# A change to a kernel

A Trainium2 kernel in raw Bass. Each change is traced through the code before it is run; then its result is given, and at the end why.

## The inputs

From the reference program:

~~~python
kernel_name = 'mk_conv_seq_d2_conv_nchw96_d1e003'
~~~

The reference program's inputs, by name, type and shape:

~~~text
x: float32 [16, 96, 64, 64]
L0_conv_fc1_w: float32 [96, 96]
L0_conv_fc1_b: float32 [96]
L0_conv_fc1_s: float32 [96]
L0_conv_fc1_t: float32 [96]
L0_conv_ew: float32 [192, 192]
L0_conv_eb: float32 [192]
L0_conv_es: float32 [192]
L0_conv_et: float32 [192]
L0_conv_fc2_w: float32 [96, 192]
L0_conv_fc2_b: float32 [96]
L0_conv_fc2_s: float32 [96]
L0_conv_fc2_t: float32 [96]
L1_conv_w1: float32 [576, 96]
L1_conv_g1: float32 [576]
L1_conv_b1: float32 [576]
L1_conv_m1: float32 [576]
L1_conv_v1: float32 [576]
L1_conv_wd: float32 [576, 1, 3, 3]
L1_conv_gd: float32 [576]
L1_conv_bd: float32 [576]
L1_conv_md: float32 [576]
L1_conv_vd: float32 [576]
L1_conv_w2: float32 [96, 576]
L1_conv_g2: float32 [96]
L1_conv_b2: float32 [96]
L1_conv_m2: float32 [96]
L1_conv_v2: float32 [96]
~~~

## The kernel

This version passes the check below. Parts that the changes do not touch are left out, as marked.

~~~python
import concourse.bass as bass
from concourse import mybir
from contextlib import ExitStack
B, C, H, W = 16, 96, 64, 64
WS = 8
NODES = WS * WS
O = 2 * C
KN = 8
HID = 576
FULL, HALF = HID // 128, HID % 128
PAIRS = (H // WS) * (W // WS) // 2
CHUNKS = H // WS
PPC = PAIRS // CHUNKS
CW = WS * W
STRIP = 16
STRIPS = H // STRIP
SLOTS = PAIRS // STRIPS
TAPS = 9
MISC = 3
PADW = W + 2
ONE128 = 128
NPAIRS, NSTRIPS = B * PAIRS, B * STRIPS
def valid(v, n):
    return not isinstance(v, int) or 0 <= v < n
FC1_AT = {5: (0, 7), 6: (1, 0), 13: (1, 1), 14: (1, 2), 21: (1, 3), 22: (1, 4), 29: (1, 5), 30: (1, 6)}
SSQ_AT = {2: (0, 5), 3: (0, 6), 6: (0, 7), 10: (1, 0), 18: (1, 1), 19: (1, 2), 22: (1, 3), 26: (1, 4)}
FC1_FIRST = {16: (1, 0), 17: (1, 1), 19: (1, 2), 20: (1, 3), 22: (1, 4), 29: (1, 5), 30: (1, 6)}
SSQ_FIRST = {17: (1, 0), 18: (1, 1), 20: (1, 2), 22: (1, 3), 26: (1, 4)}
NORMS_AT = 7
INV_AT = {8: 0}
ROWS_AT = 9
XN_AT = {11: 0, 12: 1, 13: 2, 14: 3}
W1_AT = {-1: [(0, 0), (0, 1), (0, 2)], 0: [(1, 0)], 1: [(1, 1), (1, 2)], 2: [(2, 0), (2, 1), (2, 2)],
         3: [(3, 0), (3, 1), (3, 2)], 4: [(4, 0), (4, 2)]}
KEEP_AT = {-2: (0, 1), 2: (2, 3)}
UPPER_AT, LOWER_AT = {3: FULL}, {5: FULL}
TAP0_AT = {}
TAP0_LATE = {0: [0], 1: [1], 3: [2], 4: [3], 5: [4]}
RELU2_AT = {6: [0], 7: [1], 10: [2, 4], 11: [3]}
W2_AT = {12: 0, 14: 1, 15: 2, 16: 3}
TAP_COUNTS = [3, 4, 4, 4, 5, 5, 5, 4, 2]
PRODUCT_AT = {0: 0, 1: 1, 6: 2, 7: 3}
SUM_AT = {5: (0,), 6: (1,), 9: (2,), 10: (3,)}
SELF_AT = {2: 'self_half', 3: 'self_full', 4: 'self_half', 5: 'self_full'}
ORDER = ('ssq', 'fc1', 'inv', 'self_full', 'self_half', 'fc2', 'w1', 'w2')
ADD_AT = {o + 1: q for o, q in W2_AT.items() if q % 2 == 1}
STORE_AT = {o + 3: q for o, q in W2_AT.items() if q % 2 == 1}
FIRST = [(g, k) for k in range(1, TAPS - 1) for g in (0, 1)]
SECOND = [(2, 1), (3, 1), (2, 2), (3, 2), (4, 1), (2, 3), (3, 3), (4, 2), (2, 4), (4, 3), (3, 4), (2, 5), (4, 4), (3, 5),
          (2, 6), (4, 5), (3, 6), (2, 7), (4, 6), (3, 7), (4, 7), (4, 8)]
TAP_AT = {2 + n: (FIRST + SECOND)[sum(TAP_COUNTS[:n]):sum(TAP_COUNTS[:n + 1])]
          for n in range(len(TAP_COUNTS))}
def w1_slot(gr, m):
    return next(o for o, parts in W1_AT.items() if (gr, m) in parts)
def w1_last(t, gr):
    return (gr, 2 if t == 0 else 1 if gr < FULL else 0)
def due_in(table, b, p):
    found = []
    for o in sorted(table, reverse=True):
        if (p - o) % SLOTS == 0:
            k = (p - o) // SLOTS - 2
            if valid(STRIPS * b + k, NSTRIPS):
                found.append((o, k % STRIPS, STRIPS * b + k, table[o]))
    return found
def misc_jobs(b, p):
    jobs = []
    half = p // 16
    bi = b + half
    c0 = 4 if half == 0 else 0
    q = p % 16
    first = isinstance(b, int) and b < 0
    for kind, table in (("ssq", SSQ_FIRST if first else SSQ_AT), ("fc1", FC1_FIRST if first else FC1_AT)):
        if p in table:
            ahead, c = table[p]
            if valid(b + ahead, B):
                jobs.append((kind, b + ahead, c))
    if q in INV_AT and valid(bi, B):
        jobs.append(("inv", bi, c0 + INV_AT[q]))
    if p % SLOTS in SELF_AT and valid(b, B):
        jobs.append((SELF_AT[p % SLOTS], b, p // PPC))
    if p % 4 == 1:
        bc, c = (b, (p - 5) // 4) if p >= 5 else (b - 1, CHUNKS - 1)
        if valid(bc, B):
            jobs.append(("fc2", bc, c))
    for _, t, s, fours in due_in(W2_AT, b, p):
        jobs.append(("w2", t, s, fours))
    for _, t, s, parts in due_in(W1_AT, b, p):
        jobs += [("w1", t, s, part) for part in parts if part[1] < 2 or t == 0]
    jobs.sort(key=lambda job: ORDER.index(job[0]))
    return jobs
PART_STARTS = (0.25, 0.5, 0.75)
def part_of(jobs, part):
    return [k for k in range(len(jobs)) if sum(k >= f * len(jobs) for f in PART_STARTS) == part]
def jobs_in(b, upto=PAIRS):
    return sum(len(misc_jobs(b, p)) for p in range(16 if b < 0 else 0, upto))
PER_IMAGE = jobs_in(1)
BEFORE = {-1: 0, 0: jobs_in(-1)}
# ... lines 98 to 101 left out
def jobs_before(b):
    return BEFORE[b] if isinstance(b, int) else BEFORE[1] + (b - 1) * PER_IMAGE
def job_at(b, p, kind, which):
    n = 0
    for pp in range(16 if isinstance(b, int) and b < 0 else 0, PAIRS):
        for j in misc_jobs(b, pp):
            n += 1
            if pp == p and j[0] == kind and j[-1] == which:
                return jobs_before(b) + n
    raise AssertionError((b, p, kind, which))
def bank_of(b, p, k):
    if not isinstance(b, int):
        b = 1
    return (jobs_in(b, p) + k) % MISC
def bank_free(b, p, k):
    if not isinstance(b, int):
        b = 1
    i = jobs_in(b, p) + k
    if i >= MISC:
        return MISC
    backs = []
    for n in [] if b < 0 else [jobs_in(0), jobs_in(1)] if b == 1 else [jobs_in(b - 1)]:
        backs += [i + n - j for j in range(n) if j % MISC == i % MISC][-1:]
    return min(backs, default=i + 1)
def when(b, p, ago):
    p -= ago
    return (b, p) if p >= 0 else (b - 1, p + PAIRS)
def tap_number(s, g, k):
    return s * len(FIRST + SECOND) + (FIRST + SECOND).index((g, k)) + 1
def last_tap(s, g):
    return tap_number(s, g, TAPS - 2 if g < FULL else TAPS - 1)
def sums_of(g, start, n):
    return slice(g * STRIP * W + start, g * STRIP * W + start + n)
def rows_of(g, first, end):
    return slice((STRIP + 2) * g + first, (STRIP + 2) * g + end)
def due(count):
    return not isinstance(count, int) or count > 0
def build(nc, x, p97, p128, rows97, consts, consts128, consts16, out):
    f32, f16, u32 = mybir.dt.float32, mybir.dt.float16, mybir.dt.uint32
    ALU, ACT, AX = mybir.AluOpType, mybir.ActivationFunctionType, mybir.AxisListType
    ctx = ExitStack()
    with ctx:
        def sb(name, shape, dt=f32):
            return ctx.enter_context(nc.sbuf_tensor(name, shape, dt))
        def pb(name, shape):
            return ctx.enter_context(nc.psum_tensor(name, shape, f32))
        def sem(name):
            return ctx.enter_context(nc.semaphore(name))
        w97 = sb("w97", [C + 1, P97])
# ... lines 151 to 164 left out
        def col97(k):
            return w97[0:C, k:k + 1]
        fc1T = w97[0:C, 0:C]
        w1T = w97[0:C, C:C + HID]
# ... lines 169 to 171 left out
        wd = w128[:, 9 * C:9 * C + 45].rearrange("p (g k) -> p g k", g=5)
# ... lines 173 to 181 left out
        LK = c16[:, 256:256 + KN * 128].rearrange("p (k m) -> p k m", k=KN)
# ... lines 183 to 192 left out
        rows_dram = nc.dram_tensor("rows_dram", [2, 4 * CW], f32, kind="Internal").ap()
# ... lines 194 to 198 left out
        VU = sb("VU", [128, 2, 2, O])
        MV = sb("MV", [128, 2, 2, KN * NODES])
        onehots = sb("onehots", [128, KN * NODES])
        nodesVU = sb("nodesVU", [128, 2, O])
        g = sb("g", [128, 2, 3, NODES, KN])
        gself = sb("gself", [128, 2, PPC, 3, NODES])
        gflat = g[:, 0].rearrange("p c n k -> p (c n k)")
        c16f = gflat[:, 0:C16]
        r97 = g[0:C + 1, 1].rearrange("p c n k -> p (c n k)")[:, 0:3 * O]
        hid = sb("hid", [128, 2, PPC, 3, NODES])
        x1 = sb("x1", [C, H, W])
        hpad = sb("hpad", [128, FULL * (STRIP + 2) + STRIP // 2 + 2, PADW])
        acc = sb("acc", [128, 2, (2 * FULL + 1) * STRIP * W // 2])
        tapped = sb("tapped", [128, FULL, STRIP * W])
        res = sb("res", [C, 2, CW])
        pmisc = [pb(f"pmisc{k}", [128, 512]) for k in range(MISC)]
# ... lines 215 to 218 left out
        pg = [pb(f"pg{k}", [128, 512]) for k in range(2)]
        w97_load, param_load, consts_ready, bn_sqrt_in, bn_sqrt_out = (sem(n) for n in (
            "w97_load", "param_load", "consts_ready", "bn_sqrt_in", "bn_sqrt_out"))
        dve_setup, act_setup = sem("dve_setup"), sem("act_setup")
        xin_load = [sem(f"xin_load{k}") for k in range(2)]
        x1_sum = [sem(f"x1_sum{k}") for k in range(4)]
        out_sum = [sem(f"out_sum{k}") for k in range(2)]
        store_done = [sem(f"store_done{k}") for k in range(2)]
        misc_ready, misc_evac = sem("misc_ready"), sem("misc_evac")
        ysq_ready, pool_step, inv_ready, rows_stored, rows_loaded, xn_ready = (sem(n) for n in (
            "ysq_ready", "pool_step", "inv_ready", "rows_stored", "rows_loaded", "xn_ready"))
        xs_ready = sem("xs_ready")
        score_ready, top8_ready, idx_ready, a_ready, feat_ready = (sem(n) for n in (
            "score_ready", "top8_ready", "idx_ready", "a_ready", "feat_ready"))
        featT_ready, featT_evac, onehot_in, onehot_ready = (sem(n) for n in (
            "featT_ready", "featT_evac", "onehot_in", "onehot_ready"))
        onehot_moved, vu_moved = sem("onehot_moved"), sem("vu_moved")
        vu_ready, vu_evac, gather_ready, gelu_done, chunk_ready = (sem(n) for n in (
            "vu_ready", "vu_evac", "gather_ready", "gelu_done", "chunk_ready"))
        kept, kept_half = sem("kept"), sem("kept_half")
        product_done = sem("product_done")
        tap_sum = [sem(f"tap_sum{k}") for k in range(FULL)]
        sp_passed, pool_passed, dve_passed = sem("sp_passed"), sem("pool_passed"), sem("dve_passed")
        hid_ready, tap0_done, tap_done, relu_done = (sem(n) for n in (
            "hid_ready", "tap0_done", "tap_done", "relu_done"))
        block = ctx.enter_context(nc.Block())
        def image_loop(eng, image, tail):
            image(-1, 16, PAIRS)
            image(0, 0, PAIRS)
            with eng.Fori(1, B - 2, 2) as b:
                image(b, 0, PAIRS)
                image(b + 1, 0, PAIRS)
            image(B - 1, 0, PAIRS)
            image(B, 0, tail)
        @block.sync
        def _(sp):
            xv = x.rearrange("b c row col -> b c (row col)")
            ov = out.rearrange("b c row col -> b c (row col)")
            def load_half(b, h):
                sp.dma_start(xin[:, h, :], xv[b, :, h * 4 * CW:(h + 1) * 4 * CW]).then_inc(xin_load[h], 16)
# ... lines 259 to 266 left out
            def store_norms(b, p, bi, h):
                fb, fp = when(b, p, ROWS_AT - 8)
                sp.wait_ge(misc_evac, job_at(fb, fp, "inv", 4 * h))
                sp.sem_inc(sp_passed, 1)
                sp.dma_start(rows_dram.rearrange("k (r n) -> (k r) n", n=128), norm_rows[:, :]).then_inc(rows_stored, 16)
            def broadcast_norms(bi, h):
                n = 2 * bi + h
                sp.wait_ge(rows_stored, 16 * (n + 1))
                sp.sem_inc(sp_passed, 1)
                if due(count := 4 * n):
                    sp.wait_ge(xn_ready, count)
                sp.sem_inc(sp_passed, 1)
                rows = invb[:, :, :].rearrange("p c n -> p (c n)")
                sp.dma_start(rows[0:C, :], rows_dram[0:1, :].to_broadcast([C, 4 * CW])).then_inc(rows_loaded, 16)
                sp.dma_start(rows[C:C + 1, :], rows_dram[1:2, :]).then_inc(rows_loaded, 16)
            def move_tables(P, p):
                if due(count := 3 * P - 3):
                    sp.wait_ge(gather_ready, count)
                sp.sem_inc(sp_passed, 1)
                if due(count := P + 1):
                    sp.wait_ge(vu_evac, count)
                sp.sem_inc(sp_passed, 1)
                for k in range(2):
                    for w in range(2):
                        sp.dma_start(VU[64 * k:64 * k + 64, p % 2, w, :], nodesVU[64 * w:64 * w + 64, k, :]).then_inc(vu_moved, 16)
            def move_onehots(P, p):
                if due(count := P + 1):
                    sp.wait_ge(onehot_ready, count)
                sp.sem_inc(sp_passed, 1)
                for w in range(2):
                    sp.dma_start(MV[0:64, p % 2, w, :], onehots[64 * w:64 * w + 64, :]).then_inc(onehot_moved, 16)
            def image(b, p0, p1):
                for p in range(p0, p1):
                    P = PAIRS * b + p
# ... lines 301 to 314 left out
                    for o, t, s, gr in due_in(UPPER_AT, b, p):
# ... lines 316 to 318 left out
                        if t == 0:
                            sp.dma_start(hpad[0:64, (STRIP + 2) * gr + 0, 1:W + 1], zrow[0:64, :]).then_inc(kept_half, 16)
                        else:
                            sp.dma_start(hpad[0:64, rows_of(gr, 0, 2), :], hpad[64:128, rows_of(gr, 8, 10), :]).then_inc(kept_half, 16)
                    for o, t, s, gr in due_in(LOWER_AT, b, p):
                        fb, fp = when(b, p, o - w1_slot(gr, 0))
                        sp.wait_ge(misc_evac, job_at(fb, fp, "w1", (gr, 0)))
                        sp.sem_inc(sp_passed, 1)
                        sp.dma_start(hpad[64:128, rows_of(gr, 0, 2), :], hpad[0:64, rows_of(gr, 8, 10), :]).then_inc(kept_half, 16)
                    for o, t, s, q in due_in(STORE_AT, b, p):
                        sp.wait_ge(out_sum[q // 2], 16 * (s + 1))
                        sp.sem_inc(sp_passed, 1)
                        c = 2 * t + q // 2
                        bs = b if p - o >= 2 * SLOTS else b - 1
# ... lines 333 to 335 left out
            for k in range(2):
                sp.wait_ge(store_done[k], 16 * NSTRIPS)
        @block.gpsimd
        def _(pool):
            pool.wait_ge(consts_ready, 2)
            xv = x.rearrange("b c row col -> b c (row col)")
            x1v = x1[:, :, :].rearrange("c row col -> c (row col)")
            def add_input(b, p, bc, c):
                pool.wait_ge(misc_evac, job_at(b, p, "fc2", c))
                pool.sem_inc(pool_passed, 1)
                nc.gpsimd.dma_start(x1v[:, c * CW:(c + 1) * CW], xv[bc, :, c * CW:(c + 1) * CW],
                                    accum_op=ALU.add).then_inc(x1_sum[c % 4], 16)
            def keep(t, s, gr):
                if due(count := last_tap(s - 1, gr)):
                    pool.wait_ge(tap_done, count)
                pool.sem_inc(pool_passed, 1)
                if due(count := FULL * (s - 1) + gr + 1):
                    pool.wait_ge(product_done, count)
                pool.sem_inc(pool_passed, 1)
                if t == 0:
                    nc.gpsimd.tensor_copy(hpad[:, (STRIP + 2) * gr + 0, 1:W + 1], zrow[:, :]).then_inc(kept, 1)
                else:
                    nc.gpsimd.tensor_copy(hpad[:, rows_of(gr, 0, 2), :], hpad[:, rows_of(gr, STRIP, STRIP + 2), :]).then_inc(kept, 1)
            def add_product(t, s, gr):
                pool.wait_ge(product_done, FULL * s + gr + 1)
                pool.sem_inc(pool_passed, 1)
                pool.wait_ge(tap_done, last_tap(s, gr))
                pool.sem_inc(pool_passed, 1)
                nc.gpsimd.dma_start(acc[:, t % 2, sums_of(gr, 0, STRIP * W)], tapped[:, gr, :],
                                    accum_op=ALU.add).then_inc(tap_sum[gr], 16)
            def add_x1(b, p, o, t, s, q):
                fb, fp = when(b, p, 1)
                pool.wait_ge(misc_evac, job_at(fb, fp, "w2", q))
                pool.sem_inc(pool_passed, 1)
                c = 2 * t + q // 2
                nc.gpsimd.dma_start(res[:, q // 2, :], x1v[:, c * CW:(c + 1) * CW],
                                    accum_op=ALU.add).then_inc(out_sum[q // 2], 16)
            def inverse_norms(b, p, bi, h):
                n = 2 * bi + h
                fb, fp = when(b, p, 1)
                if due(count := job_at(fb, fp, "ssq", 4 * h + 3)):
                    pool.wait_ge(misc_evac, count)
                if due(count := 32 * n):
                    pool.wait_ge(rows_loaded, count)
                pool.sem_inc(pool_passed, 1)
                inv = norms[:, 0, :]
                nc.gpsimd.tensor_scalar(clamped[:, :], ssq[:, :], 1e-24, None, ALU.max).then_inc(pool_step, 1)
                pool.wait_ge(pool_step, 4 * n + 1)
                nc.gpsimd.tensor_tensor(inv, clamped[:, :], expo[:, 0:1].to_broadcast([128, 4 * PPC]),
                                        ALU.pow).then_inc(pool_step, 1)
                pool.wait_ge(pool_step, 4 * n + 2)
                nc.gpsimd.tensor_tensor(sqn[:, 0, :], ssq[:, :], inv, ALU.mult).then_inc(pool_step, 1)
                pool.wait_ge(pool_step, 4 * n + 3)
                nc.gpsimd.tensor_tensor(sqn[:, 1, :], sqn[:, 0, :], inv, ALU.mult).then_inc(pool_step, 1)
                pool.wait_ge(pool_step, 4 * n + 4)
                pool.sem_inc(pool_passed, 1)
                nc.gpsimd.tensor_scalar(norms[:, 1, :], sqn[:, 1, :], -0.5, None, ALU.mult).then_inc(inv_ready, 1)
            def stationary_copy(bi, c):
                pool.wait_ge(xn_ready, CHUNKS * bi + c + 1)
                if due(count := PPC * (CHUNKS * bi + c - 3)):
                    pool.wait_ge(score_ready, count)
                pool.sem_inc(pool_passed, 1)
                nc.gpsimd.tensor_copy(xs[0:C, c % 4, :], xn[0:C, c % 4, :]).then_inc(xs_ready, 1)
            def image(b, p0, p1):
                for p in range(p0, p1):
                    h = 1 if p < 16 else 0
                    bi = b if h else b + 1
                    if p % 16 == NORMS_AT and valid(bi, B):
                        inverse_norms(b, p, bi, h)
                    for o, t, s, groups in due_in(KEEP_AT, b, p):
                        for gr in groups:
                            keep(t, s, gr)
                    for o, t, s, groups in due_in(SUM_AT, b, p):
                        for gr in groups:
                            add_product(t, s, gr)
                    for o, t, s, q in due_in(ADD_AT, b, p):
                        add_x1(b, p, o, t, s, q)
                    if p % 16 in XN_AT and valid(bi, B):
                        stationary_copy(bi, 4 * h + XN_AT[p % 16])
                    if p % 4 == 1:
                        bc, c = (b, (p - 5) // 4) if p >= 5 else (b - 1, CHUNKS - 1)
                        if valid(bc, B):
                            add_input(b, p, bc, c)
            image_loop(pool, image, TAIL)
        @block.tensor
        def _(pe):
            def shared_job(b, p, k, job):
                n = jobs_before(b) + jobs_in(b if isinstance(b, int) else 1, p) + k
                if due(count := n - bank_free(b, p, k) + 1):
                    pe.wait_ge(misc_evac, count)
                ps = pmisc[bank_of(b, p, k)]
                kind = job[0]
                if kind == "fc1":
                    bi, c = job[1:]
                    if c % 4 == 0:
                        if due(count := 16 * (bi + 1)):
                            pe.wait_ge(xin_load[c // 4], count)
                    last = nc.tensor.matmul(ps[0:C, :], fc1T, xin[:, c // 4, (c % 4) * CW:(c % 4 + 1) * CW],
                                            start=True, stop=True)
                elif kind == "ssq":
                    bi, c = job[1:]
                    if due(count := CHUNKS * bi + c + 1):
                        pe.wait_ge(ysq_ready, count)
                    for j in range(PPC):
                        last = nc.tensor.matmul(ps[:, j:j + 1], ysq[:, c % 2, j * 128:(j + 1) * 128], ones[:, :],
                                                start=True, stop=True)
                elif kind == "inv":
                    bi, c = job[1:]
                    pe.wait_ge(inv_ready, 2 * bi + c // 4 + 1)
# ... lines 445 to 486 left out
                else:
# ... lines 488 to 495 left out
                    last = nc.tensor.matmul(ps[0:C, 0:4 * W], w2T[:, FULL + q // 2, :],
                                            acc[:, par, sums_of(FULL, (q % 2) * 4 * W, 4 * W)],
                                            start=False, stop=True)
                last.then_inc(misc_ready, 1)
            def pair(p):
                p %= PAIRS
                return p // PPC, (p % PPC) * 128
            def scores(b, P, p):
# ... lines 504 to 509 left out
                S = pscore[:, 0:NODES]
# ... lines 511 to 513 left out
                for w in range(2):
                    last = nc.tensor.matmul(S[64 * w:64 * w + 64, :], Imask, negI, start=False, stop=True)
                last.then_inc(score_ready, 1)
            def feature_transpose(P, p):
                if due(count := P + 1):
                    pe.wait_ge(feat_ready, count)
                if due(count := P):
                    pe.wait_ge(featT_evac, count)
                nc.tensor.matmul(pfeat[:, 0:NODES], feat[:, p % 2, :], I2,
                                 start=True, stop=True).then_inc(featT_ready, 1)
            def expand(P, p):
                if due(count := P + 1):
                    pe.wait_ge(featT_evac, count)
                if due(count := P + 1):
                    pe.wait_ge(vu_evac, count)
                for k in range(KN):
                    last = nc.tensor.matmul(pone[:, k, :], LK[:, k, :], featT[:, p % 2, :], start=True, stop=True)
                last.then_inc(onehot_in, 1)
            def values(P, p):
                c, o = pair(p)
                if due(count := P):
                    pe.wait_ge(onehot_ready, count)
                last = nc.tensor.matmul(pvu[:, 0:2 * O], y[:, c, o:o + 128], wVU[:, 0:2, :].rearrange("p k o -> p (k o)"),
                                        start=True, stop=True)
                last.then_inc(vu_ready, 1)
            def gather(P, p, part):
                n = 3 * P + part
# ... lines 541 to 547 left out
                else:
                    for w in range(2):
                        last = nc.tensor.matmul(ps[64 * w:64 * w + 64, :], VU[:, r, w, ONE128:O], cols[w],
                                                start=True, stop=True)
                last.then_inc(gather_ready, 1)
            pe.wait_ge(consts_ready, 1)
            def image(b, p0, p1):
                for p in range(p0, p1):
                    P = PAIRS * b + p
# ... lines 557 to 585 left out
        def _(act):
            def shared_evac(b, p, k, job):
# ... lines 588 to 591 left out
                if kind == "fc1":
# ... lines 593 to 599 left out
                    nc.scalar.activation(dst, src, ACT.Identity, bias=l0sc[:, 0:1],
                                         scale=col97(V97 + 1)).then_inc(misc_evac, 1)
                    act.wait_ge(misc_evac, n + 1)
                    nc.scalar.activation(ysq[:, c % 2, :], y[0:C, c, :], ACT.Square).then_inc(ysq_ready, 1)
                elif kind == "ssq":
# ... lines 605 to 608 left out
                    nc.scalar.activation(ssq[:, (c % 4) * PPC:(c % 4 + 1) * PPC], ps[:, 0:PPC],
                                         ACT.Copy).then_inc(misc_evac, 1)
                elif kind == "inv":
                    bi, c = job[1:]
                    if due(count := 16 * (2 * bi + c // 4)):
                        act.wait_ge(rows_stored, count)
                    nc.scalar.activation(norm_rows[:, :], ps[0:8 * PPC, 0:128], ACT.Copy).then_inc(misc_evac, 1)
                elif kind == "self_full" or kind == "self_half":
                    bi, c = job[1:]
# ... lines 618 to 632 left out
                elif kind == "w1":
                    t, s, (gr, m) = job[1:]
                    if m == 0:
                        if due(count := last_tap(s - 1, gr)):
                            act.wait_ge(tap_done, count)
                        if gr < FULL and due(count := FULL * (s - 1) + gr + 1):
                            act.wait_ge(product_done, count)
                    sc, sh = sc1[:, gr:gr + 1], sh1[:, gr:gr + 1]
                    if m == 2:
                        h = 128 if gr < FULL else HALF
                        nc.scalar.activation(hpad[0:h, (STRIP + 2) * gr + 1, 1:W + 1], ps[0:h, 0:W], ACT.Relu, bias=sh[0:h, :],
                                             scale=sc[0:h, :]).then_inc(misc_evac, 1)
                    elif gr < FULL or t < STRIPS - 1:
                        if gr == FULL:
# ... lines 647 to 653 left out
                        nc.scalar.activation(hpad[:, rows_of(gr, r0, r1), 1:W + 1],
                                             ps[:, 0:(r1 - r0) * W].rearrange("p (row col) -> p row col", col=W),
                                             ACT.Relu, bias=sh, scale=sc).then_inc(misc_evac, 1)
                    else:
                        act.wait_ge(kept_half, 32 * s + 16)
                        nc.scalar.activation(hpad[64:128, (STRIP + 2) * gr + 9, 1:W + 1], zrow[64:128, :], ACT.Copy)
                        for h, n in ((0, 8), (64, 7)):
                            last = nc.scalar.activation(
                                hpad[h:h + 64, rows_of(gr, 2, 2 + n), 1:W + 1],
                                ps[h:h + 64, 0:n * W].rearrange("p (row col) -> p row col", col=W),
                                ACT.Relu, bias=sh[h:h + 64, :], scale=sc[h:h + 64, :])
                        last.then_inc(misc_evac, 1)
                else:
                    t, s, q = job[1:]
# ... lines 668 to 673 left out
            def featT_copy(P, p):
                act.wait_ge(featT_ready, P + 1)
                if due(count := P - 1):
                    act.wait_ge(onehot_in, count)
                nc.scalar.activation(featT[:, p % 2, :], pfeat[:, 0:NODES], ACT.Copy).then_inc(featT_evac, 1)
            def feature_square(P, p):
                act.wait_ge(a_ready, P + 1)
                nc.scalar.activation(feat[:, p % 2, 2 * KN:4 * KN], feat[:, p % 2, 0:2 * KN], ACT.Square).then_inc(feat_ready, 1)
            def onehot(P, p):
                act.wait_ge(onehot_in, P + 1)
                if due(count := 32 * P):
                    act.wait_ge(onehot_moved, count)
                nc.scalar.activation(onehots[:, :].rearrange("p (n k) -> p n k", k=KN), pone.rearrange("p k n -> p n k"),
                                     ACT.Relu, bias=nbias, scale=1.0).then_inc(onehot_ready, 1)
            def vu_copy(P, p):
                act.wait_ge(vu_ready, P + 1)
                if due(count := 64 * P):
                    act.wait_ge(vu_moved, count)
                nc.scalar.activation(nodesVU[:, :, :], pvu[:, 0:2 * O].rearrange("p (k o) -> p k o", k=2),
                                     ACT.Copy).then_inc(vu_evac, 1)
            def gelu(P, p, part):
                act.wait_ge(gather_ready, 3 * P + part + 1)
                if part == 0:
                    if due(count := P - 1):
                        act.wait_ge(hid_ready, count)
                nc.scalar.activation(g[:, p % 2, part, :, :],
                                     pg[(3 * p + part) % 2][:, :].rearrange("p (n k) -> p n k", k=KN),
                                     ACT.Gelu).then_inc(gelu_done, 1)
            def tap0(b, p, o, t, s, gr):
                if gr < FULL:
                    act.wait_ge(kept, FULL * s + gr + 1)
                else:
                    act.wait_ge(kept_half, 32 * s + 32)
                fb, fp = when(b, p, o - w1_slot(*w1_last(t, gr)))
                act.wait_ge(misc_evac, job_at(fb, fp, "w1", w1_last(t, gr)))
                rows = STRIP if gr < FULL else STRIP // 2
                nc.scalar.activation(acc[:, t % 2, sums_of(gr, 0, rows * W)].rearrange("p (row col) -> p row col", col=W),
                                     hpad[:, rows_of(gr, 0, rows), 0:W], ACT.Copy, scale=wd[:, gr, 0:1]).then_inc(tap0_done, 1)
            def tap_product(b, p, s, gr):
                if due(count := 16 * s):
                    act.wait_ge(tap_sum[gr], count)
                nc.scalar.activation(tapped[:, gr, :].rearrange("p (row col) -> p row col", col=W),
                                     hpad[:, rows_of(gr, 2, 2 + STRIP), 2:2 + W], ACT.Copy,
                                     scale=wd[:, gr, TAPS - 1:TAPS]).then_inc(product_done, 1)
            def relu2(s, par, gr):
                if gr < FULL:
                    act.wait_ge(tap_sum[gr], 16 * (s + 1))
                else:
                    act.wait_ge(tap_done, last_tap(s, gr))
                n = STRIP * W if gr < FULL else STRIP * W // 2
                nc.scalar.activation(acc[:, par, sums_of(gr, 0, n)], acc[:, par, sums_of(gr, 0, n)], ACT.Relu,
                                     bias=shd[:, gr:gr + 1], scale=scd[:, gr:gr + 1]).then_inc(relu_done, 1)
            act.wait_ge(bn_sqrt_in, 4)
            nc.scalar.activation(v2_row, v2_row, ACT.Sqrt).then_inc(bn_sqrt_out, 1)
            nc.scalar.activation(bn[:, 0:2, :], bn[:, 0:2, :], ACT.Sqrt).then_inc(bn_sqrt_out, 1)
            nc.scalar.activation(tmp2[:, 0:1], tmp2[:, 0:1], ACT.Sqrt).then_inc(bn_sqrt_out, 1)
            act.wait_ge(consts_ready, 1)
            def image(b, p0, p1):
                for p in range(p0, p1):
                    P = PAIRS * b + p
                    if isinstance(b, int) and b == -1 and p == 16 + NORMS_AT:
                        act.wait_ge(consts_ready, 2)
                    jobs = misc_jobs(b, p)
                    h = 1 if p < 16 else 0
                    bi = b if h else b + 1
# ... lines 739 to 742 left out
                    for k in part_of(jobs, 0):
                        shared_evac(b, p, k, jobs[k])
                    for o, t, s, groups in due_in(TAP0_AT, b, p):
                        for gr in groups:
                            tap0(b, p, o, t, s, gr)
                    if valid(P + 1, NPAIRS):
                        onehot(P + 1, p + 1)
                    if valid(P, NPAIRS):
                        gelu(P, p, 1)
                    for k in part_of(jobs, 1):
                        shared_evac(b, p, k, jobs[k])
                    for k in part_of(jobs, 2) + part_of(jobs, 3):
                        shared_evac(b, p, k, jobs[k])
                    if valid(P + 2, NPAIRS):
                        vu_copy(P + 2, p + 2)
                    if valid(P + 3, NPAIRS):
                        feature_square(P + 3, p + 3)
                    if valid(P, NPAIRS):
                        gelu(P, p, 2)
                    for o, t, s, groups in due_in(TAP0_LATE, b, p):
                        for gr in groups:
                            tap0(b, p, o, t, s, gr)
                    for _, t, s, gr in due_in(PRODUCT_AT, b, p):
                        tap_product(b, p, s, gr)
                    for _, t, s, groups in due_in(RELU2_AT, b, p):
                        for gr in groups:
                            relu2(s, t % 2, gr)
            image_loop(act, image, TAIL)
        @block.vector
        def _(dve):
            steps = [0]
            def step(ins):
                steps[0] += 1
                ins.then_inc(dve_setup, 1)
                dve.wait_ge(dve_setup, steps[0])
            nc.vector.memset(ones[:, :], 1.0)
            nc.vector.memset(y[C:C + 1, :, :], 1.0)
            nc.vector.memset(xs[C:C + 1, :, :], 1.0)
            dve.wait_ge(w97_load, 16)
            for k, v in ((0, V97), (1, V97 + 3)):
                step(nc.vector.tensor_tensor(l0sc[:, k:k + 1], col97(v), col97(v + 1), ALU.mult))
                step(nc.vector.tensor_tensor(l0sc[:, k:k + 1], l0sc[:, k:k + 1], col97(v + 2), ALU.add))
            dve.sem_inc(consts_ready, 1)
            nc.vector.memset(hpad[:, :, 0:1], 0.0)
            nc.vector.memset(hpad[:, :, W + 1:PADW], 0.0)
            nc.vector.memset(zrow[:, :], 0.0)
            nc.vector.memset(feat[:, :, :], 0.0)
            nc.vector.memset(expo[:, :], -0.5)
            dve.wait_ge(param_load, 80)
            EPS = 1e-5
            nc.vector.tensor_scalar(bn[:, 0, :], bnp[:, 3, :], EPS, None, ALU.add).then_inc(bn_sqrt_in, 1)
            nc.vector.tensor_scalar(bn[:, 1, :], bnp[:, 7, :], EPS, None, ALU.add).then_inc(bn_sqrt_in, 1)
            nc.vector.tensor_scalar(tmp2[:, 0:1], col97(V97 + 9), EPS, None, ALU.add).then_inc(bn_sqrt_in, 1)
            nc.vector.tensor_scalar(v2_row, v2_row, EPS, None, ALU.add).then_inc(bn_sqrt_in, 1)
            step(nc.vector.tensor_copy(c16[:, :], c16f[:, :]))
            for r in range(2):
# ... lines 799 to 808 left out
            step(nc.vector.tensor_tensor(wVU[C:C + 1, 1, :], wVU[C:C + 1, 1, :],
                                         w97[C:C + 1, 0:O], ALU.add))
            dve.wait_ge(bn_sqrt_out, 3)
            step(nc.vector.reciprocal(bn[:, 0:2, :], bn[:, 0:2, :]))
            step(nc.vector.reciprocal(tmp2[:, 0:1], tmp2[:, 0:1]))
# ... lines 814 to 824 left out
            def largest(P, p):
                if due(count := P + 1):
                    dve.wait_ge(score_ready, count)
                dve.sem_inc(dve_passed, 1)
                nc.vector.max(top8[:, p % 2, :], pscore[:, 0:NODES]).then_inc(top8_ready, 1)
            def indices(P, p):
                r = p % 2
                if due(count := P + 1):
                    dve.wait_ge(top8_ready, count)
                dve.sem_inc(dve_passed, 1)
                nc.vector.max_index(idx[:, r, :], top8[:, r, :], pscore[:, 0:NODES]).then_inc(idx_ready, 1)
            def feature_a(P, p):
                r = p % 2
                if due(count := P + 1):
                    dve.wait_ge(idx_ready, count)
                if due(count := P - 1):
                    dve.wait_ge(featT_ready, count)
                nc.vector.scalar_tensor_tensor(out=feat[:, r, 0:2 * KN].rearrange("p (win k) -> p win k", win=2),
                                               in0=idx[:, r, :].unsqueeze(1).to_broadcast([128, 2, KN]),
                                               scalar=-32.0, in1=maskw, op0=ALU.add, op1=ALU.mult).then_inc(a_ready, 1)
            def normalise(b, p, bi, c):
                dve.wait_ge(rows_loaded, 32 * (2 * bi + c // 4 + 1))
                if due(count := PPC * (CHUNKS * bi + c - 3)):
                    dve.wait_ge(score_ready, count)
                if due(count := CHUNKS * bi + c - 3):
                    dve.wait_ge(xs_ready, count)
                nc.vector.tensor_tensor(xn[:, c % 4, :], y[:, c, :], invb[:, c % 4, :], ALU.mult).then_inc(xn_ready, 1)
            def maxima(P, p):
                c, j, r = (p % PAIRS) // PPC, p % PPC, p % 2
                if due(count := 3 * P + 3):
                    dve.wait_ge(gelu_done, count)
                nc.vector.tensor_reduce(hid[:, c % 2, j, :, :], g[:, r], op=ALU.max, axis=AX.X).then_inc(hid_ready, 1)
            def join_self(b, p, bc, c):
                if due(count := PAIRS * bc + PPC * (c + 1)):
                    dve.wait_ge(hid_ready, count)
                fb, fp = when(b, p, 3 if c % 2 else 1)
                dve.wait_ge(misc_evac, job_at(fb, fp, "self_full", c))
                dve.sem_inc(dve_passed, 1)
                nc.vector.tensor_tensor(hid[:, c % 2], hid[:, c % 2], gself[:, c % 2], ALU.max).then_inc(chunk_ready, 1)
            def tap(s, sp_, gr, k):
                dy, dx = k // 3, k % 3
                n = STRIP if gr < FULL else STRIP // 2
                src = hpad[:, rows_of(gr, dy, dy + n), dx:dx + W]
                dst = acc[:, sp_, sums_of(gr, 0, n * W)].rearrange("p (row col) -> p row col", col=W)
                wk = wd[:, gr, k:k + 1]
                if k == 1:
                    dve.wait_ge(tap0_done, 5 * s + gr + 1)
                else:
                    dve.wait_ge(tap_done, tap_number(s, gr, k - 1))
                nc.vector.scalar_tensor_tensor(out=dst, in0=src, scalar=wk, in1=dst, op0=ALU.mult,
                                               op1=ALU.add).then_inc(tap_done, 1)
            def image(b, p0, p1):
                for p in range(p0, p1):
                    P = PAIRS * b + p
                    taps = [(s, t % 2, gr, k) for _, t, s, entries in due_in(TAP_AT, b, p) for gr, k in entries]
                    new = valid(P + 3, NPAIRS)
                    h = 1 if p < 16 else 0
                    bi = b if h else b + 1
                    last = min(len(taps) - 1, 4) if p % PPC == 0 else 4
                    for a in taps[0:2]:
                        tap(*a)
                    if new:
                        largest(P + 3, p + 3)
                    if p % 16 in XN_AT and valid(bi, B):
                        normalise(b, p, bi, 4 * h + XN_AT[p % 16])
                    for a in taps[2:3]:
                        tap(*a)
                    if new:
                        indices(P + 3, p + 3)
                    for a in taps[3:last]:
                        tap(*a)
                    if new:
                        feature_a(P + 3, p + 3)
                    if valid(P - 1, NPAIRS):
                        maxima(P - 1, p - 1)
                    for a in taps[last:]:
                        tap(*a)
                    if p % PPC == 0:
                        bc, c = (b, p // PPC - 1) if p else (b - 1, CHUNKS - 1)
                        if valid(bc, B):
                            join_self(b, p, bc, c)
            image_loop(dve, image, TAIL)
TAIL = SLOTS + max(STORE_AT) + 1
P97 = C + HID + 12
P128 = 12 * C + 45 + 40
CF = 81 + NODES
C16 = 256 + KN * 128
def kernel(**inputs):
# ... lines 913 to 916 left out
    def l0(n):
        return f["L0_conv_" + n]
    def l1(n):
        return f["L1_conv_" + n]
    def grouped(v):
        v = v.reshape(HID, -1)
        full = v[:FULL * 128].reshape(FULL, 128, -1).transpose(1, 0, 2)
        half = np.concatenate([v[FULL * 128:]] * 2, 0)[:, None, :]
        return np.concatenate([full, half], 1)
# ... lines 926 to 970 left out
    args = [nc.dram_tensor(f"in_{n}_dram", a.shape, mybir.dt.from_np(a.dtype), kind="ExternalInput").ap()
            for n, a in arrays.items()]
    out = nc.dram_tensor("out_0_dram", f["x"].shape, mybir.dt.float32, kind="ExternalOutput").ap()
# ... lines 974 to 977 left out
~~~

## The check

Each version is built for the chip and then run in the instruction-level simulator with its race detector on. The run must end, and the outputs must be finite and agree with the reference within bounds. A version can fail by a data race, a semaphore race, a deadlock, NaN or inf, wrong values, a read of memory that it has not written, or a refusal by the build. The simulator fills memory that was never written with NaN and refuses most reads of bytes that still belong to an earlier tile.

## Change 1, to the kernel above

~~~diff
--- before.py
+++ after.py
@@ -38,7 +38,8 @@
 TAP0_LATE = {0: [0], 1: [1], 3: [2], 4: [3], 5: [4]}
 RELU2_AT = {6: [0], 7: [1], 10: [2, 4], 11: [3]}
 W2_AT = {12: 0, 14: 1, 15: 2, 16: 3}
-TAP_COUNTS = [3, 4, 4, 4, 5, 5, 5, 4, 2]
+TAP_COUNTS = [3, 3, 4, 4, 4, 5, 4, 4, 3]
+EARLY_PRODUCT_AT, EARLY_SUM_AT = {3: 2, 4: 3}, {4: 2, 5: 3}
 PRODUCT_AT = {0: 0, 1: 1, 6: 2, 7: 3}
 SUM_AT = {5: (0,), 6: (1,), 9: (2,), 10: (3,)}
 SELF_AT = {2: 'self_half', 3: 'self_full', 4: 'self_half', 5: 'self_full'}
@@ -46,8 +47,8 @@
 ADD_AT = {o + 1: q for o, q in W2_AT.items() if q % 2 == 1}
 STORE_AT = {o + 3: q for o, q in W2_AT.items() if q % 2 == 1}
 FIRST = [(g, k) for k in range(1, TAPS - 1) for g in (0, 1)]
-SECOND = [(2, 1), (3, 1), (2, 2), (3, 2), (4, 1), (2, 3), (3, 3), (4, 2), (2, 4), (4, 3), (3, 4), (2, 5), (4, 4), (3, 5),
-          (2, 6), (4, 5), (3, 6), (2, 7), (4, 6), (3, 7), (4, 7), (4, 8)]
+SECOND = [(2, 1), (3, 1), (2, 2), (4, 1), (3, 2), (2, 3), (4, 2), (3, 3), (4, 3), (2, 4), (4, 4), (3, 4), (2, 5),
+          (4, 5), (3, 5), (2, 6), (4, 6), (3, 6), (4, 7), (4, 8)]
 TAP_AT = {2 + n: (FIRST + SECOND)[sum(TAP_COUNTS[:n]):sum(TAP_COUNTS[:n + 1])]
           for n in range(len(TAP_COUNTS))}
 def w1_slot(gr, m):
@@ -129,7 +130,9 @@
 def tap_number(s, g, k):
     return s * len(FIRST + SECOND) + (FIRST + SECOND).index((g, k)) + 1
 def last_tap(s, g):
-    return tap_number(s, g, TAPS - 2 if g < FULL else TAPS - 1)
+    return tap_number(s, g, TAPS - 2 if g < 2 else TAPS - 3 if g < FULL else TAPS - 1)
+def sums_before(s, g):
+    return s if g < 2 else 2 * s
 def sums_of(g, start, n):
     return slice(g * STRIP * W + start, g * STRIP * W + start + n)
 def rows_of(g, first, end):
@@ -236,7 +239,7 @@
         vu_ready, vu_evac, gather_ready, gelu_done, chunk_ready = (sem(n) for n in (
             "vu_ready", "vu_evac", "gather_ready", "gelu_done", "chunk_ready"))
         kept, kept_half = sem("kept"), sem("kept_half")
-        product_done = sem("product_done")
+        product_done, early_done = sem("product_done"), sem("early_done")
         tap_sum = [sem(f"tap_sum{k}") for k in range(FULL)]
         sp_passed, pool_passed, dve_passed = sem("sp_passed"), sem("pool_passed"), sem("dve_passed")
         hid_ready, tap0_done, tap_done, relu_done = (sem(n) for n in (
@@ -363,6 +366,11 @@
                 pool.sem_inc(pool_passed, 1)
                 nc.gpsimd.dma_start(acc[:, t % 2, sums_of(gr, 0, STRIP * W)], tapped[:, gr, :],
                                     accum_op=ALU.add).then_inc(tap_sum[gr], 16)
+            def add_early(t, s, gr):
+                pool.wait_ge(early_done, 2 * s + gr - 1)
+                pool.sem_inc(pool_passed, 1)
+                nc.gpsimd.dma_start(acc[:, t % 2, sums_of(gr, 0, STRIP * W)], tapped[:, gr, :],
+                                    accum_op=ALU.add).then_inc(tap_sum[gr], 16)
             def add_x1(b, p, o, t, s, q):
                 fb, fp = when(b, p, 1)
                 pool.wait_ge(misc_evac, job_at(fb, fp, "w2", q))
@@ -405,6 +413,8 @@
                     for o, t, s, groups in due_in(KEEP_AT, b, p):
                         for gr in groups:
                             keep(t, s, gr)
+                    for o, t, s, gr in due_in(EARLY_SUM_AT, b, p):
+                        add_early(t, s, gr)
                     for o, t, s, groups in due_in(SUM_AT, b, p):
                         for gr in groups:
                             add_product(t, s, gr)
@@ -710,14 +720,21 @@
                 nc.scalar.activation(acc[:, t % 2, sums_of(gr, 0, rows * W)].rearrange("p (row col) -> p row col", col=W),
                                      hpad[:, rows_of(gr, 0, rows), 0:W], ACT.Copy, scale=wd[:, gr, 0:1]).then_inc(tap0_done, 1)
             def tap_product(b, p, s, gr):
-                if due(count := 16 * s):
+                if due(count := 16 * sums_before(s, gr) + (16 if gr >= 2 else 0)):
+                    act.wait_ge(tap_sum[gr], count)
+                dx, k = (2, TAPS - 1) if gr < 2 else (1, TAPS - 2)
+                nc.scalar.activation(tapped[:, gr, :].rearrange("p (row col) -> p row col", col=W),
+                                     hpad[:, rows_of(gr, 2, 2 + STRIP), dx:dx + W], ACT.Copy,
+                                     scale=wd[:, gr, k:k + 1]).then_inc(product_done, 1)
+            def early_product(b, p, s, gr):
+                if due(count := 16 * sums_before(s, gr)):
                     act.wait_ge(tap_sum[gr], count)
                 nc.scalar.activation(tapped[:, gr, :].rearrange("p (row col) -> p row col", col=W),
                                      hpad[:, rows_of(gr, 2, 2 + STRIP), 2:2 + W], ACT.Copy,
-                                     scale=wd[:, gr, TAPS - 1:TAPS]).then_inc(product_done, 1)
+                                     scale=wd[:, gr, TAPS - 1:TAPS]).then_inc(early_done, 1)
             def relu2(s, par, gr):
                 if gr < FULL:
-                    act.wait_ge(tap_sum[gr], 16 * (s + 1))
+                    act.wait_ge(tap_sum[gr], 16 * sums_before(s + 1, gr))
                 else:
                     act.wait_ge(tap_done, last_tap(s, gr))
                 n = STRIP * W if gr < FULL else STRIP * W // 2
@@ -762,6 +779,8 @@
                     for o, t, s, groups in due_in(TAP0_LATE, b, p):
                         for gr in groups:
                             tap0(b, p, o, t, s, gr)
+                    for _, t, s, gr in due_in(EARLY_PRODUCT_AT, b, p):
+                        early_product(b, p, s, gr)
                     for _, t, s, gr in due_in(PRODUCT_AT, b, p):
                         tap_product(b, p, s, gr)
                     for _, t, s, groups in due_in(RELU2_AT, b, p):
@@ -867,7 +886,9 @@
                 src = hpad[:, rows_of(gr, dy, dy + n), dx:dx + W]
                 dst = acc[:, sp_, sums_of(gr, 0, n * W)].rearrange("p (row col) -> p row col", col=W)
                 wk = wd[:, gr, k:k + 1]
-                if k == 1:
+                if k == 1 and gr in (2, 3):
+                    dve.wait_ge(tap_sum[gr], 32 * s + 16)
+                elif k == 1:
                     dve.wait_ge(tap0_done, 5 * s + gr + 1)
                 else:
                     dve.wait_ge(tap_done, tap_number(s, gr, k - 1))
@@ -880,7 +901,7 @@
                     new = valid(P + 3, NPAIRS)
                     h = 1 if p < 16 else 0
                     bi = b if h else b + 1
-                    last = min(len(taps) - 1, 4) if p % PPC == 0 else 4
+                    last = max(3, min(len(taps) - 1, 4)) if p % PPC == 0 else 4
                     for a in taps[0:2]:
                         tap(*a)
                     if new:
~~~

### Trace

1. Hunks in order.
 - `TAP_COUNTS` gets new values; `EARLY_PRODUCT_AT` and `EARLY_SUM_AT` are new tables for groups 2 and 3.
 - `SECOND` loses (2,7) and (3,7), and is reordered.
 - `last_tap` ends groups 2 and 3 at tap 6; `sums_before` counts two sums a strip for them.
 - A semaphore `early_done` is added.
 - Pool gains `add_early` (DMA from `tapped` into `acc`, increments `tap_sum[gr]`), called before `add_product`.
 - ACT: `tap_product` computes tap 7 for groups 2 and 3; `early_product` computes tap 8; `relu2` waits for doubled counts; a call site is added.
 - DVE: `tap` with k = 1 in groups 2 and 3 waits on `tap_sum`; `last` gets a floor of 3.

2. Tap tables. The counts 3+3+4+4+4+5+4+4+3 total 34. `FIRST` has 14 entries. `SECOND` has 20: six for group 2, six for group 3, eight for group 4. The total is 34, so no tap is dropped. Group 2 runs 1 to 6, group 3 runs 1 to 6, group 4 runs 1 to 8, each ascending. `tap_number` uses the list length, so it rescales to 34 a strip. Slots: offset 2 has 3 taps, 3 has 3, 4 and 5 finish `FIRST`; 6 has (2,1),(3,1),(2,2),(4,1); 7 has (3,2),(2,3),(4,2),(3,3),(4,3); 8 has (2,4),(4,4),(3,4),(2,5); 9 has (4,5),(3,5),(2,6),(4,6); 10 has (3,6),(4,7),(4,8).

3. Are all nine taps counted once for groups 2 and 3? Tap 0 is from `tap0`, 1 to 6 from DVE. `dx, k = (2, TAPS - 1) if gr < 2 else (1, TAPS - 2)` gives k = 7 with dx 1, and 7 % 3 = 1, 7 // 3 = 2 matches rows 2 to 17. The early one keeps dx = 2 and weight column 8. All nine occur once.

4. Slices on DVE. `SLOTS` is 8, `PPC` is 4. At p % 8 == 0 only offset 8 is due, 4 taps: last = max(3, min(3,4)) = 3, so [0:2], [2:3], [3:3], [3:] cover all. At p % 8 == 4, 4 taps, the same. With no taps, last is 3 and every slice is empty. At p % 8 == 2, six taps (offset 10 of the old strip first, as `due_in` sorts descending) with last = 4. Issue order therefore matches `tap_number`.

5. `tap_sum[2]`, by hand. Strip 0: `early_product` waits for 0 (skipped), `early_done` reaches 1; `add_early` waits 2*0+2-1 = 1; its DMA takes `tap_sum[2]` to 16. DVE (2,1) waits 16. `tap_product` waits 0+16. `add_product` waits for `product_done` 3 and tap (2,6); the sum reaches 32. `relu2` waits 16*2 = 32. Strip 1: early waits 32, then 48, then 64. Strip 63 ends at 2048. For group 3 `early_done` is 2s+2, in agreement with order of offsets 3 and 4.

6. Can two DMAs on one `tap_sum` be in flight, so that 48 is met by a mixture? The Trainium skill's DMA page warns that shared counts in flight can pass early. The late DMA of s needs `product_done`, whose product waited for 32s+16. The early DMA of s+1 needs `early_done`, whose product waited for 32(s+1). They strictly alternate; the mixture cannot occur.

7. `tapped[:, gr, :]`: early writes after the late DMA of s-1 has landed; late writes after the early DMA of s has landed. Each DMA reads after its product's own semaphore. Both write-after-read hazards close on those waits.

8. `acc` for group 2: does the early accumulation follow `tap0`? `TAP0_LATE` issues group 2 at offset 3, and the early loop follows it in the same slot on ACT. For group 3 both are at 4. `early_done` is attached to a later ACT instruction. The Trainium skill's PSUM page calls the ScalarE queue strict FIFO; it speaks less directly of completion between two ACT writes. The kernel itself signals several activations by the last one's increment (`last.then_inc(misc_evac, 1)` over hpad rows), and the ACT stream pipelines in order, so `early_done` covers `tap0`. Then `add_early` waits on it and DVE waits for the DMA. The dropped `tap0_done` wait is thus replaced by a longer chain, which carries the hpad ordering as well: `tap0` waited for `kept` and the w1 evacuations.

9. hpad. Early reads rows 2 to 17, columns 2 to 65, all valid once `w1_last` is evacuated; `tap0` in front waited for `misc_evac` on that job. The next strip's w1 with m = 0 waits `product_done` FULL*(s-1)+gr+1, and that product followed the early one through `tap_sum`. `keep` rewrites rows 0 and 1 only: tap 7 and tap 8 do not read them, and taps 1 to 6 are covered by `last_tap`.

10. `add_product` for groups 2 and 3 needs (gr,6): on offset 9 and 10 in DVE, and `SUM_AT` is 9 and 10. The DVE accumulation into `acc` precedes the DMA by `tap_done`. `relu2` waits for the second sum, so it sees both.

11. Deadlock by slots. Pool at offset 4 waits on ACT's end of offset 3; at 5 on ACT's end of 4. DVE needs these sums at 6. `early_product` at 3 waits for the prior strip's group 2 late sum, offset 9, which is slot 1 here; group 3 at 4 waits for offset 10, slot 2. Every dependence points back at least one slot.

12. A same-slot change: (4,8) now is the third tap at offset 10, after `largest`, while ACT's `relu2` for group 4 ends that slot. Does this add a cycle? ACT already executes `feature_square(P + 3)` before it, which waits for `feature_a`, later on DVE than (4,8) and `largest`. No new dependence. `keep` for group 3 at pool slot 2 waits for (3,6), first in DVE's list there, so that also advances. The PE order within a slot is partly left out, but nothing in it is changed.

13. Pool's extra blocking at 4 and 5 precedes `stationary_copy` and `add_input`; the things waited for are ACT's previous slot, which needs no later pool work. Group 4's (4,1) at offset 6 follows its `tap0` at 5.

14. Build matters. `early_done` adds one semaphore beside some sixty. No buffer grows. `sums_before(s + 1, gr)` is a linear expression like `16 * (2 * bi + h)` forms used elsewhere. The new ACT operands are SBUF with fp32 and column scales as before; the accumulating DMA is issued from gpsimd, which the Trainium skill's DMA page requires.

15. Weighing: no count, order or operand fails on the printed lines. The riskiest new access is the early accumulation into `acc` between `tap0` and tap 1; `pool.wait_ge(early_done, 2 * s + gr - 1)` and `dve.wait_ge(tap_sum[gr], 32 * s + 16)` close it. The forecast is a pass.

Verdict before the run: it passes the check (chance of passing: 86 in 100).

### Result

The version passed the check. It also gave the right result on a Trainium2 chip.

## Why change 1 passed

A near version failed with a data race:

~~~text
RaceCondition: Single-core race (core 0)
READ(acc) without proper synchronization with prior op WRITE(acc) which is DVE instruction #157, but this READ is only synchronized with DVE instructions through #156.
[cut]
~~~

From that version to this one:

~~~diff
--- before.py
+++ after.py
@@ -39,5 +39,5 @@
 RELU2_AT = {6: [0], 7: [1], 10: [2, 4], 11: [3]}
 W2_AT = {12: 0, 14: 1, 15: 2, 16: 3}
-TAP_COUNTS = [3, 4, 3, 4, 4, 5, 4, 4, 3]
+TAP_COUNTS = [3, 3, 4, 4, 4, 5, 4, 4, 3]
 EARLY_PRODUCT_AT, EARLY_SUM_AT = {3: 2, 4: 3}, {4: 2, 5: 3}
 PRODUCT_AT = {0: 0, 1: 1, 6: 2, 7: 3}
@@ -902,5 +902,5 @@
                     h = 1 if p < 16 else 0
                     bi = b if h else b + 1
-                    last = min(len(taps) - 1, 4) if p % PPC == 0 else 4
+                    last = max(3, min(len(taps) - 1, 4)) if p % PPC == 0 else 4
                     for a in taps[0:2]:
                         tap(*a)
~~~

The easiest break was in how `image` on VectorE cuts the tap list. `tap(*a)` runs over `taps[0:2]`, `taps[2:3]`, `taps[3:last]` and `taps[last:]`, which, with `last` as either version computes it, partition the list only if `last` is at least 3 or the list is empty. That rule comes from the code.

The near version gave offset 4 three taps. At p % 8 == 4 its `last` was min(2, 4) = 2, so `taps[2:3]` and `taps[2:]` both issued (1, 5). The repeat adds the tap's product a second time and increments `tap_done` once more than `tap_number` counts.

The message fits. Just before the repeat stands `maxima`, whose `hid_ready` is waited on by `join_self` just after it. Likely #156 is that `maxima`, #157 the repeat, and the reader (1, 6). Its wait for `tap_number` of (1, 5) is already met by the first copy.

Here offsets 4 and 8 each hold four taps, so `last` is 3 and each tap issues once. Either differing line alone would avoid the repeat: with these counts the floor `max(3, ...)` changes nothing at a full slot (not run separately). The doubled `tap_sum` counts alternate through their waits, as the code shows.

The trace in hindsight. The forecast was right, and step 4 decided it: four taps at p % 8 == 0 and 4, `last` 3, nothing repeated. It did not say what a three-tap slot would do under the old expression.

Step 11 is false in "Every dependence points back at least one slot": `add_product` at offsets 9 and 10 waits on (2, 6) and (3, 6), which DVE issues at offsets 9 and 10, the same slots, as step 10 itself records.

Step 8 inferred that `early_done` covers `tap0` from queue order and from other uses in the kernel; the pass settles that for the checker, and one correct chip run agrees without proving it. Step 12 noted that the PE order is partly left out. The pass also settles the deadlock doubt.

To carry over. When a change redistributes a list that is issued through several slices with a computed cut, evaluate the cut for the shortest non-empty list in each slot: overlapping slices issue an operation twice and put its semaphore count one ahead of the numbering that waits rely on.
